# A change to a kernel

A Trainium2 kernel in raw Bass. Each change is traced through the code before it is run; then its result is given, and at the end why.

## The inputs

The reference program's inputs, by name, type and shape:

~~~text
L0_attn_hidden_state: float32 [2, 512, 256]
L0_attn_ln_w: float32 [256]
L0_attn_ln_b: float32 [256]
L0_attn_Wk: float32 [256, 256]
L0_attn_Wv: float32 [256, 256]
L0_attn_Wr: float32 [256, 256]
L0_attn_Wo: float32 [256, 256]
L0_attn_mix_k: float32 [256]
L0_attn_mix_v: float32 [256]
L0_attn_mix_r: float32 [256]
L0_attn_time_decay: float32 [256]
L0_attn_current_token_weight: float32 [256]
L0_ffn_router_w: float32 [256, 16]
L0_ffn_router_b: float32 [16]
L0_ffn_expert_w: float32 [256, 256]
L0_ffn_expert_b: float32 [256]
L1_attn_Wq: float32 [256, 256]
L1_attn_Wk: float32 [256, 256]
L1_attn_Wv: float32 [256, 256]
L1_attn_Wb: float32 [256, 16]
L1_attn_Wo: float32 [256, 256]
L1_attn_conv_q: float32 [4]
L1_attn_conv_k: float32 [4]
L1_attn_conv_v: float32 [4]
L1_attn_onorm_w: float32 [16]
L1_ffn_w12: float32 [8, 256, 256]
L1_ffn_w3: float32 [8, 256, 128]
L1_ffn_router_w: float32 [8, 256]
L1_ffn_expert_bias: float32 [8]
L1_ffn_sw1: float32 [1024, 256]
L1_ffn_sw2: float32 [1024, 256]
L1_ffn_sw3: float32 [256, 1024]
~~~

## The kernel

This version passes the check below. Parts that the changes do not touch are left out, as marked.

~~~python
from contextlib import ExitStack
import concourse.bass as bass
from concourse import mybir
F32 = mybir.dt.float32
F32R = mybir.dt.float32r
U32 = mybir.dt.uint32
ALU = mybir.AluOpType
ACT = mybir.ActivationFunctionType
AX_X = mybir.AxisListType.X
P = 128
B, T, D = 2, 512, 256
N = B * T
NT = N // P
TB = T // P
C = D // P
LN_EPS = 1e-5
class Core:
# ... lines 18 to 65 left out
    def late_weights(self, ins):
        sb = self.sb
        E, self.SH = 8, 1024 // P
# ... lines 69 to 78 left out
        self.router = sb("router", [E, D])
# ... lines 80 to 83 left out
        self.ffn_loads = [
# ... lines 85 to 89 left out
            (self.router[:], ins["L1_ffn_router_w"]),
# ... lines 91 to 96 left out
    def turn_groups(self, pe, groups, banks):
        for n in groups:
            if n >= len(banks):
                pe.wait_ge(self.sem("ffn_w_replaced"), n - len(banks) + 1)
            for i, tile in enumerate(self.all_tiles()[n]):
                last = self.nc.tensor.transpose(self.ps[:, banks[n % len(banks)], i * P:(i + 1) * P], tile,
                                                self.ident[:])
            last.then_inc(self.sem("ffn_w_turned"), 1)
    def keep_groups(self, act, groups, banks):
        for n in groups:
            act.wait_ge(self.sem("ffn_w_turned"), n + 1)
            self.nc.scalar.copy(four_tiles(self.all_tiles()[n]), self.ps[:, banks[n % len(banks)], :]
# ... lines 109 to 118 left out
    def up_tiles(self, k):
        SH, a0, groups = self.SH, 4 * k, []
        for which in range(2):
            for c in range(C):
                cols = slice(c * P, (c + 1) * P)
                if a0 < SH:
                    groups.append([(self.sw1, self.sw2)[which][:, a, cols] for a in range(a0, a0 + 4)])
                else:
                    groups.append([self.w12[:, 2 * (a - SH) + which, cols] for a in range(a0, a0 + 4)])
# ... lines 128 to 192 left out
    def __init__(self, core, name="ln"):
# ... lines 194 to 258 left out
def time_mixing(core, ins):
    nc, sem, norm, x = core.nc, core.sem, core.norm, core.x
    KEY, VALUE, GATE, OUT = range(4)
    with ExitStack() as own:
        def sb(name, shape):
            return own.enter_context(nc.sbuf_tensor(name, shape, F32))
# ... lines 265 to 278 left out
        xs = sb("xs", [P, C, B, T + 1])
        diff = sb("diff", [P, C, B, T])
        mixed = sb("mixed", [P, C, B, T])
        k = sb("k", [P, C, B, T])
        v = sb("v", [P, C, B, T])
        r = sb("r", [P, C, B, T])
        top = sb("top", [P, C, B, T + 1])
        num = sb("num", [P, C, B, T + 1])
        den = sb("den", [P, C, B, T + 1])
        ea = sb("ea", [P, C, B, T])
        mixed_v = sb("mixed_v", [P, C, T])
# ... lines 290 to 294 left out
        WARM_PER_TILE = 5, 3
# ... lines 296 to 313 left out
        after = core.norm_after
        ps = core.ps
# ... lines 316 to 319 left out
        with nc.Block() as block:
            @block.sync
            def _(sp):
# ... lines 323 to 335 left out
            def _(pool):
                made = sem("pool_made")
                nc.gpsimd.memset(core.ident[:], 0.0).then_inc(made, 1)
                pool.wait_ge(made, 1)
                nc.gpsimd.affine_select(out=core.ident[:], in_=core.ident[:], compare_op=ALU.not_equal, fill=1.0,
# ... lines 341 to 358 left out
            def _(pe):
                pe.wait_ge(sem("pool_made"), 2)
                pe.wait_ge(vec_in, 7 * 16)
                nc.tensor.transpose(ps[:, 4, 0:7 * C], vec_rows[:], core.ident[0:7 * C, 0:7 * C]).then_inc(vec_turned, 1)
                def turn_weight(i):
                    pe.wait_ge(w_in[i], 16)
                    for h in range(C):
                        for o in range(C):
                            last = nc.tensor.transpose(ps[:, i, h * D + o * P:h * D + (o + 1) * P],
                                                       w_nat[:, i, o, h * P:(h + 1) * P], core.ident[:])
                    last.then_inc(w_turned, 1)
                def turn_rows(b):
                    for c in range(C):
                        for t in range(TB):
                            pe.wait_ge(xl_ready, b * TB + t + 1)
                            last = nc.tensor.transpose(ps[:, 4 + 2 * b + c, t * P:(t + 1) * P],
                                                       xl[:, b * TB + t, c * P:(c + 1) * P], core.ident[:])
# ... lines 376 to 385 left out
                def project(i, b):
# ... lines 387 to 393 left out
                    for o in range(C):
                        out = ps[:, bank_of[i] + 2 * b + o, :]
                        for c in range(C):
# ... lines 397 to 401 left out
                            else:
                                nc.tensor.matmul(out, w_t[:, i, c, cols], xs[:, c, b, 1:], start=c == 0, stop=False)
                                last = nc.tensor.matmul(out, w_prev[:, i - 1, c, cols], xs[:, c, b, :T], start=False,
# ... lines 405 to 409 left out
                def add_rows(b):
                    for t in tiles_of[b][::2]:
                        nc.tensor.matmul(ps[:, t // 2, :], core.ident[:], xn[:, t:t + 2, :].rearrange("p t d -> p (t d)"),
# ... lines 413 to 430 left out
                def stay_warm(bank, count=WARM_PER_TILE[0]):
                    for n in range(count):
                        nc.tensor.transpose(ps[:, bank, 0:P], core.ident[:], core.ident[:])
# ... lines 434 to 449 left out
            def _(act):
# ... lines 451 to 460 left out
                nc.scalar.copy(vec[:].rearrange("p i c -> p (i c)"), ps[:, 4, 0:7 * C]).then_inc(vec_kept, 1)
# ... lines 462 to 471 left out
                def keep_weight(i):
                    act.wait_ge(w_turned, i + 1)
                    if i in (KEY, OUT):
                        nc.scalar.copy(w_t[:, i].rearrange("p c o -> p (c o)"), ps[:, i, :]).then_inc(w_kept, 1)
# ... lines 476 to 482 left out
                def keep_projected(i, dst, b, o, kept):
                    first = 4 if i == KEY else 0
                    act.wait_ge(proj, C * (B * i + b) + o + 1)
                    nc.scalar.copy(dst[:, o, b, :], ps[:, first + 2 * b + o, :]).then_inc(kept, 1)
# ... lines 487 to 491 left out
                nc.scalar.copy(w_plain[:].rearrange("p c o -> p (c o)"), ps[:, VALUE, :])
# ... lines 493 to 528 left out
                def gates(b):
                    a(warm[:, 2 + 2 * b:3 + 2 * b], core.ones[:, 0:1], ACT.Sigmoid)
                    for o in range(C):
                        act.wait_ge(proj, C * (B * GATE + b) + o + 1)
                        a(r[:, o, b, :], ps[:, 4 + 2 * b + o, :], ACT.Sigmoid).then_inc(r_kept, 1)
# ... lines 534 to 551 left out
            def _(dve):
# ... lines 553 to 594 left out
                def mix_keys(b):
                    for c in range(C):
                        last = V.scalar_tensor_tensor(mixed[:, c, b], diff[:, c, b], vec[:, MIX_K, c:c + 1],
                                                      xs[:, c, b, :T], ALU.mult, ALU.add)
                    last.then_inc(mix_ready, 1)
                for b in range(B):
                    dve.wait_ge(xs_ready, C * (b + 1))
                    link(V.tensor_tensor(diff[:, :, b], xs[:, :, b, 1:], xs[:, :, b, :T], ALU.subtract))
                    mix_keys(b)
                for c in range(C):
                    last = V.scalar_tensor_tensor(mixed_v[:, c], diff[:, c, 0], vec[:, MIX_V, c:c + 1],
                                                  xs[:, c, 0, :T], ALU.mult, ALU.add)
# ... lines 607 to 616 left out
                def weights(b):
                    for c in range(C):
                        dve.wait_ge(k_kept, C * b + c + 1)
                        last = V.tensor_tensor_scan(top[:, c, b, 1:], decay[:, c:c + 1].to_broadcast([P, T]),
# ... lines 621 to 623 left out
                    for c in range(C):
                        V.scalar_tensor_tensor(diff[:, c, b], k[:, c, b], vec[:, BONUS, c:c + 1], top[:, c, b, :T],
# ... lines 626 to 637 left out
                def divisor(b):
                    dve.wait_ge(bonus_exp, b + 1)
                    V.tensor_tensor(ed[:, :, b], ea[:, :, b], den[:, :, b, :T], ALU.add).then_inc(den_ready, 1)
                def dividend(b):
                    link(V.tensor_tensor(mixed[:, :, b], ea[:, :, b], v[:, :, b], ALU.mult))
                    link(V.tensor_tensor(diff[:, :, b], mixed[:, :, b], num[:, :, b, :T], ALU.add))
# ... lines 644 to 704 left out
def expert_choice(core, ins, places):
    nc, sem, norm, x, ps = core.nc, core.sem, core.norm, core.x, core.ps
    after = core.norm_after
    E = 16
# ... lines 709 to 712 left out
    STAY_WARM, WARM_PER_TILE, WARM_TILES = (21, 10), 4, 6
# ... lines 714 to 718 left out
    with ExitStack() as own:
        def sb(name, shape):
            return own.enter_context(nc.sbuf_tensor(name, shape, F32))
# ... lines 722 to 724 left out
        low = sb("logit_max", [P, NT])
# ... lines 726 to 768 left out
        with nc.Block() as block:
            @block.tensor
            def _(pe):
                def stay_warm(bank, count):
                    for _ in range(count):
                        nc.tensor.transpose(ps[:, bank, 0:P], core.ident[:], core.ident[:])
                stay_warm(LATE_BANKS[1], STAY_WARM[0])
                for b in range(B):
                    pe.wait_ge(xf_ready, (b + 1) * TB // 2)
                    pe.wait_ge(sem("head_on_act"), (b + 1) * TB // 2)
                    for c in range(C):
                        for t in range(TB):
                            last = nc.tensor.transpose(ps[:, 2 * b + c, t * P:(t + 1) * P],
                                                       xf[:, b * TB + t, c * P:(c + 1) * P], core.ident[:])
# ... lines 783 to 800 left out
                for half in range(HALF):
                    last = nc.tensor.transpose(probs_t[:, half * P:(half + 1) * P],
                                               probs[:, half].rearrange("p q e -> p (q e)"), core.ident[:])
# ... lines 804 to 824 left out
                stay_warm(PROB_BANK, STAY_WARM[1])
# ... lines 826 to 828 left out
                for j in range(TB // 2):
                    pe.wait_ge(sem("head_on_act"), NT // 2 + B * (j + 1))
                    for c in range(C):
                        for b in range(B):
                            at = (c * B + b) * P
                            last = nc.tensor.transpose(ps[:, places.x_banks[j], at:at + P],
                                                       rows[:, b * TB + j, c * P:(c + 1) * P], core.ident[:])
                    last.then_inc(sem("xa_turned"), 1)
            @block.gpsimd
            def _(pool):
# ... lines 839 to 853 left out
                link(nc.gpsimd.tensor_copy(to_quarters[:].rearrange("p (q j) -> p q j", q=QUARTERS),
                                           core.ident[0:PAD, 0:PAD].unsqueeze(1).to_broadcast([PAD, QUARTERS, PAD])))
# ... lines 856 to 864 left out
            def _(act):
                after.head_on_act(act, core.ln_eps[:], x, xf, range(1, NT, 2))
                for c in range(C):
                    act.wait_ge(xf_turned, C + c + 1)
                    nc.scalar.copy(xf_t[:, c, T:], ps[:, C + c, :]).then_inc(xf_kept, 1)
                act.wait_ge(core.w_in, core.w_in_total)
                for to, source in projections(0):
                    nc.scalar.copy(to, source).then_inc(w_hi_kept, 1)
# ... lines 873 to 903 left out
            def _(dve):
# ... lines 905 to 909 left out
                for c in range(C):
                    dve.wait_ge(xf_turned, c + 1)
                    V.tensor_copy(xf_t[:, c, 0:T], ps[:, c, :]).then_inc(xf_first_kept, 1)
                V.memset(probs[:], 0.0)
                for n, ((to, source), (high, _)) in enumerate(zip(projections(1), projections(0))):
                    dve.wait_ge(w_hi_kept, n + 1)
                    last = V.tensor_tensor(to, source, high, ALU.subtract)
# ... lines 917 to 922 left out
                link(V.tensor_reduce(low[:], logits[:], AX_X, ALU.max))
                V.tensor_tensor(logits[:], logits[:], per_tile(low[:]), ALU.subtract).then_inc(exp_in, 1)
# ... lines 925 to 959 left out
                def choose():
                    link(V.tensor_scalar(tied[:], probs_t, least[:, 0:1], None, ALU.is_equal))
                    V.tensor_tensor_scan(rank[:], core.ones[:, 0:1].to_broadcast([P, HALF * P]), tied[:], 0.0,
                                         ALU.mult, ALU.add).then_inc(ties_counted, 1)
                    link(V.tensor_copy(left[:], probs_t))
                    V.scalar_tensor_tensor(over[:], left[:], least[:, 0:1], left[:], ALU.is_gt, ALU.mult)
                    V.tensor_scalar(own_least[:], core.own_strand[:], least[:, 0:1], None, ALU.mult)
                    dve.wait_ge(limit_and_g, 1)
                    V.tensor_copy(limit[:], ps[:, PICK_BANK, 0:1]).then_inc(chosen_ready, 1)
                    dve.wait_ge(chosen_ready, 1)
                    V.scalar_tensor_tensor(tied[:], rank[:], limit[:, 0:1], tied[:], ALU.is_le, ALU.mult) \
                        .then_inc(chosen_ready, 1)
                quarter_lists()
                least_chosen()
                choose()
# ... lines 975 to 1008 left out
def delta_attention(core, ins, places):
    nc, sem, norm, x, ps, ident = core.nc, core.sem, core.norm, core.x, core.ps, core.ident
# ... lines 1011 to 1013 left out
    NCH = T // CH
# ... lines 1015 to 1017 left out
    STAY_WARM = 8
# ... lines 1019 to 1025 left out
    with outer:
# ... lines 1027 to 1041 left out
        KEYS, QUERIES = 1, 2
        def of(g, which):
            return 2 * g + which
# ... lines 1045 to 1059 left out
        with stage:
# ... lines 1061 to 1072 left out
            ROW_BANKS, QK_BANK, V_BANK, K_BANK, Q_BANK = (0, 1), 2, 3, 4, 5
# ... lines 1074 to 1087 left out
            with nc.Block() as block:
                @block.gpsimd
                def _(pool):
# ... lines 1091 to 1095 left out
                def _(pe):
                    core.turn_groups(pe, core.turned_ahead, ROW_BANKS)
                    def turn_x(j):
                        pe.wait_ge(xa_ready, j - REST[0] + 1)
                        pe.wait_ge(sem("head_on_act"), NT // 2 + TB + j - REST[0] + 1)
                        for c in range(C):
                            for b in range(B):
                                at = (c * B + b) * P
                                last = nc.tensor.transpose(ps[:, X_BANKS[j], at:at + P],
                                                           xa[:, b * TB + j, c * P:(c + 1) * P], ident[:])
                        last.then_inc(x_turned, 1)
                    def project(k):
# ... lines 1108 to 1114 left out
                        for i, (ci, wp, xp) in enumerate(passes):
                            own = x_r[:, xp, ci, b * T + j * P:b * T + (j + 1) * P]
                            for bank, cols in ((QK_BANK, slice(0, 2 * D)), (V_BANK, slice(2 * D, PROJ))):
                                last = nc.tensor.matmul(ps[:, bank, 0:cols.stop - cols.start], own,
# ... lines 1119 to 1121 left out
                    def convolve(n):
                        j, m = n // GROUP, n % GROUP
                        bank = ROW_BANKS[n % 2]
# ... lines 1125 to 1130 left out
                        for which in range(3):
                            out = slice(which * P, (which + 1) * P)
                            for q in range(G):
                                b, c = q // C, q % C
                                cols = slice(which * D + c * P, which * D + (c + 1) * P)
                                last = nc.tensor.matmul(ps[strand[q], bank, out],
                                                        core.conv[:, 1 + which, m * CH:(m + 1) * CH],
                                                        rows_in[:, (B * j + b) % SLOTS, cols], start=True,
                                                        stop=m > 0 or j == 0, skip_group_check=True)
                            if m == 0 and j:
                                for q in range(G):
                                    b, c = q // C, q % C
                                    cols = slice(which * D + c * P, which * D + (c + 1) * P)
                                    last = nc.tensor.matmul(ps[q * CH:q * CH + TAPS - 1, bank, out],
                                                            core.conv[:, 1 + which, P:P + TAPS - 1],
# ... lines 1146 to 1156 left out
                    def turn(g, part):
                        bank, which = ((K_BANK, 1), (Q_BANK, 0))[part - KEYS]
# ... lines 1159 to 1163 left out
                        for i in range(GROUP):
                            last = nc.tensor.transpose(ps[:, bank, i * P:(i + 1) * P],
                                                       features(qkv[:, g * GROUP + i, which]), ident[:])
                        last.then_inc(kq_turned, 1)
                    def stay_warm(count):
                        for _ in range(count):
                            nc.tensor.transpose(ps[:, V_BANK, 0:P], ident[:], ident[:])
# ... lines 1171 to 1200 left out
                    nc.tensor.transpose(ps[:, BETA_BANK, P:2 * P], beta[:].rearrange("p n h -> p (n h)"), ident[:]) \
# ... lines 1202 to 1205 left out
                def _(act):
                    a = nc.scalar.activation
                    normed = core.norm_after
                    def keep_high(j):
                        act.wait_ge(x_turned, j + 1)
                        nc.scalar.copy(x_places[:, HI, :, :, j], ps[:, X_BANKS[j], :].rearrange("p (c b i) -> p c b i", c=C, b=B)) \
# ... lines 1212 to 1220 left out
                    def keep_rows(k):
# ... lines 1222 to 1224 left out
                        nc.scalar.copy(rows_in[:, k % SLOTS, 0:2 * D], ps[:, QK_BANK, :]).then_inc(rows_on_act, 1)
                    def keep_keys(g):
                        act.wait_ge(kq_turned, of(g, KEYS))
                        nc.scalar.copy(k_t[:, g * GROUP:(g + 1) * GROUP].rearrange("p n q i -> p (n q i)"),
                                       ps[:, K_BANK, :]).then_inc(kq_kept, 1)
                    def keep_queries(g):
                        act.wait_ge(kq_turned, of(g, QUERIES))
                        nc.scalar.copy(qkv_rows[:, g * GROUP:(g + 1) * GROUP, 0],
                                       ps[:, Q_BANK, :].rearrange("p (n f) -> p n f", n=GROUP)).then_inc(kq_kept, 1)
                    def keep_gram(g):
                        act.wait_ge(gram_done, g + 1)
                        to, rows = gram_rows(n_t, g, GRAM_BANKS[g])
                        nc.scalar.copy(to, rows).then_inc(gram_kept, 1)
# ... lines 1238 to 1271 left out
                    a(beta[:].rearrange("p (j m) h -> p m j h", m=GROUP),
                      ps[:, BETA_BANK, 0:P].rearrange("p (m j h) -> p m j h", m=GROUP, j=TB), ACT.Sigmoid) \
                        .then_inc(beta_done, 1)
                    act.wait_ge(beta_on_pe, 2)
                    nc.scalar.copy(beta_t[:], ps[:, BETA_BANK, P:2 * P])
                    act.wait_ge(gram_done, GROUPS)
                    to, rows = gram_rows(n_t, GROUPS - 1, GRAM_BANKS[GROUPS - 1])
                    nc.scalar.copy(to[:, 0], rows[:, 0])
                    keep_queries(3)
                @block.vector
                def _(dve):
# ... lines 1283 to 1321 left out
                    def scale_rows(g, which):
                        own = slice(g * GROUP, (g + 1) * GROUP)
                        rows = qkv_rows[:, own, which].rearrange("p n (h d) -> p n h d", d=DK)
                        V.tensor_tensor(rows, rows, ss[:, own, which * HH:(which + 1) * HH].unsqueeze(3)
# ... lines 1326 to 1376 left out
        ALONE, STAY_WARM = 4, 14
# ... lines 1378 to 1390 left out
        after = core.norm_after
# ... lines 1392 to 1408 left out
        ws_done, u_ready, ku_done, state_ready = (
            [sem(f"{name}_{b}") for b in range(B)] for name in ("ws_done", "u_ready", "ku_done", "state_ready"))
# ... lines 1411 to 1436 left out
        def summed_rows(run, start, stop, width):
            first, _, own, bank, at = run
            size = (run[1] - first) * G * own
            return (ps[:, bank, at:at + size].rearrange("p (i q c) -> p i q c", q=G, c=own)
# ... lines 1441 to 1447 left out
        with nc.Block() as block:
            @block.tensor
            def _(pe):
                cols = n_t[:].rearrange("p n h i -> p (n h) i")
                for k in range(QUADS):
                    for i in range(ROWS):
                        last = nc.tensor.transpose(ps[:, k, i * P:(i + 1) * P], cols[:, :, k * ROWS + i], ident[:])
                    last.then_inc(n_turned, 1)
                def turn_rows(k, bank, rows):
                    for i, r in enumerate(rows):
                        last = nc.tensor.transpose(ps[:, bank, i * P:(i + 1) * P], inv[:, r].rearrange("p q c -> p (q c)"),
                                                   ident[:])
# ... lines 1460 to 1466 left out
                def sum_terms(j):
# ... lines 1468 to 1470 left out
                    for run in runs:
# ... lines 1472 to 1474 left out
                        last = nc.tensor.matmul(summed_rows(run, start, run[1], j + 1), ident[:],
# ... lines 1476 to 1488 left out
                def stay_warm(count):
                    for _ in range(count):
                        nc.tensor.transpose(ps[:, TURN_BANKS[0], 0:P], ident[:], ident[:])
                pe.wait_ge(nm_kept, QUADS)
                query_gram(0)
                stay_warm(STAY_WARM)
# ... lines 1495 to 1529 left out
                def turn_parts(p):
# ... lines 1531 to 1533 left out
                    for i in range(2):
                        for a in range(HG):
                            at = (i * HG + a) * P
                            last = nc.tensor.transpose(ps[:, T_BANKS[p % 2], at:at + P], y_part[:, p % 2, i, a], ident[:])
                    last.then_inc(wu_turned, 1)
                def turn_w(p):
# ... lines 1540 to 1544 left out
                    for i in range(2):
                        last = nc.tensor.transpose(ps[:, W_BANKS[p % 2], i * P:(i + 1) * P], wu[:, 0, 2 * p + i], ident[:])
                    last.then_inc(w_turned, 1)
                def idle_turns(bank, count):
                    for _ in range(count):
                        nc.tensor.transpose(ps[:, bank, 0:P], ident[:], ident[:])
# ... lines 1551 to 1597 left out
                def turn(g):
                    pe.wait_ge(on_ready, g + 1)
                    for q in range(G):
                        last = nc.tensor.transpose(ps[:, OUT_BANKS[g], q * P:(q + 1) * P],
                                                   o[:, g % 2, q * P:(q + 1) * P], ident[:])
# ... lines 1603 to 1650 left out
            def _(act):
# ... lines 1652 to 1662 left out
                nc.scalar.copy(diagonal, beta_t[:].rearrange("p (q i) -> p q i", q=G)).then_inc(diagonal_set, 1)
# ... lines 1664 to 1669 left out
                def keep_qk(g):
                    act.wait_ge(qk_done, g + 1)
                    to, rows = gram_rows(qk_t, g, Q_GRAM_BANKS)
                    nc.scalar.copy(to, rows).then_inc(qk_kept, 1)
# ... lines 1674 to 1678 left out
                for which, part in enumerate((K_, V_)):
                    nc.scalar.copy(key_value[:, :, :, which], qkv[:, :, part - 1]).then_inc(pairs_ready, 1)
# ... lines 1681 to 1689 left out
                def keep_inverted(p):
# ... lines 1691 to 1694 left out
                    nc.scalar.copy(to, rows).then_inc(y_on[0], 1)
                def keep_parts(p):
                    act.wait_ge(wu_turned, p + 1)
                    to, rows = parts_rows(p)
                    nc.scalar.copy(to, rows).then_inc(parts_on[1], 1)
                def keep_w(p):
                    act.wait_ge(w_turned, p + 1)
                    to, rows = w_rows(p)
                    nc.scalar.copy(to, rows).then_inc(w_on[0], 1)
# ... lines 1704 to 1710 left out
                def spread_u(n):
# ... lines 1712 to 1715 left out
                    for b in range(B):
                        act.wait_ge(u_ready[b], n + 1)
                        for q in strands_of[b]:
                            nc.scalar.copy(u_place[strand[q], n % U_SLOTS, :, q, :],
# ... lines 1720 to 1729 left out
                def keep_turned(g):
# ... lines 1731 to 1733 left out
                    nc.scalar.copy(o_t[:, g % 2], ps[:, OUT_BANKS[g], :]).then_inc(ot_kept, 1)
# ... lines 1735 to 1769 left out
            def _(pool):
# ... lines 1771 to 1779 left out
                g_.tensor_scalar(minus_ident, ident[:], -1.0, 0.0, ALU.mult, ALU.add).then_inc(minus_made, 1)
# ... lines 1781 to 1796 left out
            def _(dve):
# ... lines 1798 to 1952 left out
def expert_mixture(core, ins, out):
    nc, sem, norm, x, ps, ident = core.nc, core.sem, core.norm, core.x, core.ps, core.ident
    E = 8
# ... lines 1956 to 1962 left out
    with ExitStack() as own:
        def sb(name, shape, dt=F32):
            return own.enter_context(nc.sbuf_tensor(name, shape, dt))
# ... lines 1966 to 1972 left out
        router_t = sb("router_t", [P, C, E])
        scores = sb("scores", [P, NT, E])
# ... lines 1975 to 1990 left out
        hidden_r = sb("hidden_r", [P, 2, 2, T], F32R)
        hidden = core.third[:, 0:4 * T].rearrange("p (a t) -> p a t", a=4)
        xm_t = core.third[:, 0:4 * T].rearrange("p (c n) -> p c n", c=C)
        gated = core.third[:, 4 * T:6 * T].rearrange("p (a t) -> p a t", a=2)
        spare = core.third[:, 6 * T:]
# ... lines 1996 to 1998 left out
        both, upto_tile = (spare[:, P + k * NT * E:P + (k + 1) * NT * E].rearrange("p (e t) -> p e t", e=E)
                           for k in (2, 3))
# ... lines 2001 to 2007 left out
        after = core.norm_after
        xm_ready, xm_turned, xm_kept = sem("xm_ready"), sem("xm_turned"), sem("xm_kept")
        kept_act, kept_dve = sem("ffn_w_kept"), sem("ffn_w_kept_dve")
        scores_done, scores_kept = sem("scores_done"), sem("scores_kept")
# ... lines 2012 to 2014 left out
        xm_hi_kept, xm_lo_kept, hidden_hi, hidden_lo = (sem("xm_hi_kept"), sem("xm_lo_kept"), sem("hidden_hi"),
# ... lines 2016 to 2025 left out
        def quad(k):
            tiles_, a0 = core.up_tiles(k), 4 * k
            groups_ = []
            for which in range(2):
                for c in range(C):
                    if a0 < SH:
                        places = [(gate_r, up_r)[which][:, part, c, a0:a0 + 4, :] for part in (HI, LO)]
                    else:
                        places = [routed_up[:, part, c, a0 - SH:a0 - SH + 4, which * P:(which + 1) * P]
                                  for part in (HI, LO)]
                    groups_.append((tiles_[C * which + c], [four(ap) for ap in places]))
# ... lines 2037 to 2041 left out
        AHEAD, PER_STEP = 8, (0, 2, 2, 2, 2, 2, 3, 3)
# ... lines 2043 to 2050 left out
        COUNT_STEP, PLACE_STEP, WEIGH_STEP, LOAD_STEPS = 1, 1, 5, (5, 6, 7)
        def groups_of(step):
            start = AHEAD + sum(PER_STEP[:step])
            return range(start, start + PER_STEP[step]) if step < len(PER_STEP) else ()
        def shared(n):
            return n + 1 if n < EARLY else n + 1 + SLOTS
        def tile(j):
            return EARLY + j + 1
        def up_bank(n):
            if n > EARLY and (n - EARLY) % 2:
                return 0
            return 4 + 2 * ((n - EARLY) % 2)
        def summed(t):
            return ps[:, t // 2, t % 2 * D:(t % 2 + 1) * D]
        def turned_rows(j):
            return ps[:, j % 2, 0:D]
        def ups(n):
            return 2 * (n + 1) if n < EARLY else 2 * (n + 1) + SLOTS
        def up_tile(j):
            return 2 * EARLY + j + 1
# ... lines 2071 to 2107 stand in the diff
                                                skip_group_check=True)
                    last.then_inc(scores_done, 1)
                def up(n):
                    b, a = n // SH, n % SH
                    bank = up_bank(n)
                    pe.wait_ge(xm_lo_kept, C * (b + 1))
                    if n >= 2:
                        pe.wait_ge(prod_ready, shared(n - 2))
                    if n == EARLY:
                        pe.wait_ge(prod_ready, tile(SLOTS - 1))
                    if n == EARLY + 1:
# ... lines 2119 to 2137 stand in the diff
                                                    hidden_r[:, n % 2, hp, t * P:(t + 1) * P],
                                                    down_r[:, wp, a, :], start=a == 0 and i == 0 and t % 2 == 0,
                                                    stop=a == SH - 1 and i == len(PRODUCTS) - 1,
                                                    skip_group_check=True)
                        if n == STEPS - 1 and t == 1:
                            last.then_inc(down_done, 1)
                    last.then_inc(down_done, 1)
                def combine(t):
                    pe.wait_ge(results_in[t // 2], 16 * 4)
                    pe.wait_ge(kept_act, SHARES_MADE)
                    for k in range(2):
                        last = nc.tensor.matmul(summed(t), shares[:, k, t - TB],
                                                found[:, k, t], start=False, stop=True, skip_group_check=True)
                    return last
                expert = {}
                def own_experts(start, stop):
                    pe.wait_ge(routed, OWNED)
                    _, loaded = nc.values_load_multi_w_load_instructions(
# ... lines 2156 to 2158 left out
                def turn_rows(j):
                    if j in ROW_PARTS:
                        pe.wait_ge(rows_in[ROW_PARTS.index(j)], 16)
                    if j >= 2:
                        pe.wait_ge(xm_lo_kept, KEPT_LO + j - 1)
                    else:
                        pe.wait_ge(xm_ready, Y_READY + 2 * (j + 1))
                    for c in range(C):
                        last = nc.tensor.transpose(turned_rows(j)[:, c * P:(c + 1) * P], rows[:, j, c * P:(c + 1) * P],
                                                   ident[:])
                    last.then_inc(xm_turned, 1)
                def up_routed(j):
                    pe.wait_ge(xm_lo_kept, KEPT_LO + j + 1)
# ... lines 2172 to 2174 left out
                    for i, (c, wp, xp) in enumerate((c, *parts) for c in range(C) for parts in PRODUCTS):
                        last = nc.tensor.matmul(ps[:, 4 + j % 2, 0:2 * P], rows_t[j % 2][:, xp, c],
                                                routed_up[:, wp, c, bass.DynSlice(expert[j], 1), :], start=i == 0,
                                                stop=i == C * len(PRODUCTS) - 1)
                    last.then_inc(up_done, 1)
                def turn_hidden(j):
                    pe.wait_ge(prod_ready, tile(j))
                    if j:
                        pe.wait_ge(hidden_lo, tile(j - 1))
                    nc.tensor.transpose(ps[:, 6, 0:P], routed_hidden[:, j % 3], ident[:]).then_inc(scores_done, 1)
                def down_routed(j):
                    pe.wait_ge(hidden_lo, tile(j))
                    if j:
                        pe.wait_ge(rows_kept, j)
                    for i, (wp, hp) in enumerate(PRODUCTS):
                        last = nc.tensor.matmul(ps[:, 7, 0:D], routed_t[j % 2][:, hp],
# ... lines 2191 to 2200 stand in the diff
                        down(n - LAG)
                    if n in LOAD_STEPS:
                        own_experts(8 * LOAD_STEPS.index(n), min(8 * LOAD_STEPS.index(n) + 8, SLOTS))
                for n in range(EARLY - LAG, EARLY - 1):
                    down(n)
                down(EARLY - 1)
                for j in range(SLOTS + 2):
                    if j < SLOTS:
                        turn_rows(j)
                    if 1 <= j <= SLOTS:
                        up_routed(j - 1)
                    if j >= 3:
                        turn_hidden(j - 3)
                    if j >= 4:
                        down_routed(j - 4)
                up(EARLY)
                turn_hidden(SLOTS - 1)
                for n in range(EARLY + 1, STEPS + LAG):
                    if n < STEPS:
                        up(n)
                    if n - LAG == STEPS - 1:
                        combine(TB)
                        combine(TB + 1)
                    if n - LAG >= EARLY:
                        down(n - LAG)
                combine(NT - 2)
                combine(NT - 1).then_inc(down_done, 1)
            @block.scalar
            def _(act):
                a = nc.scalar.activation
                def high_weights(n):
                    nc.scalar.copy(groups[n][1][HI], four_tiles(groups[n][0])).then_inc(kept_act, 1)
                after.head_on_act(act, core.ln_eps[:], x, xm, range(1, NT, 2))
                act.wait_ge(xm_turned, ROUTER)
                nc.scalar.copy(router_t[:].rearrange("p c e -> p (c e)"), ps[:, 3, 0:C * E]).then_inc(xm_kept, 1)
# ... lines 2236 to 2247 stand in the diff
                    act.wait_ge(up_done, ups(n) - 1)
                    if n >= 2:
                        act.wait_ge(prod_ready, shared(n - 2))
                    a(gated[:, n % 2, :], ps[:, up_bank(n), :], ACT.Silu).then_inc(silu_ready, 1)
                def high(n):
                    act.wait_ge(prod_ready, shared(n))
                    if n >= 2:
                        act.wait_ge(down_done, shared(n - 2))
                    nc.scalar.copy(hidden_r[:, n % 2, HI, :], hidden[:, n % 4, :]).then_inc(hidden_hi, 1)
                def high_rows(j):
                    act.wait_ge(xm_turned, ROUTER + TURNED + j + 1)
                    nc.scalar.copy(rows_t[j % 2][:, HI], turned_rows(j).rearrange("p (c f) -> p c f", c=C)) \
                        .then_inc(xm_hi_kept, 1)
                def silu_routed(j):
                    act.wait_ge(up_done, up_tile(j))
                    a(gated[:, j % 2, 0:P], ps[:, 4 + j % 2, 0:P], ACT.Silu).then_inc(silu_ready, 1)
                def high_routed(j):
                    act.wait_ge(scores_done, HIDDEN_TURNED + j + 1)
                    nc.scalar.copy(routed_t[j % 2][:, HI], ps[:, 6, 0:P]).then_inc(hidden_hi, 1)
                def keep_rows(j):
                    act.wait_ge(down_done, tile(j))
# ... lines 2269 to 2283 stand in the diff
                    if j < SLOTS:
                        high_rows(j)
                    if 1 <= j <= SLOTS:
                        silu_routed(j - 1)
                    if j == SLOTS + 2:
                        silu(EARLY)
                    if 3 <= j < SLOTS + 3:
                        high_routed(j - 3)
                    if j >= 4:
                        keep_rows(j - 4)
                for n in range(EARLY + 1, STEPS):
                    silu(n)
                    high(n - 1)
                    if n == SHARES_STEP:
                        act.wait_ge(results_out, 16 * (1 + len(RESULT_PARTS)))
                        for k in range(2):
                            for t in range(TB):
                                a(shares[:, k, t], ident[:], ACT.Copy, scale=share[:, k, TB + t:TB + t + 1]) \
                                    .then_inc(kept_act, 1)
                high(STEPS - 1)
                for b in range(B):
# ... lines 2305 to 2307 left out
                    for t in range(b * TB, (b + 1) * TB):
                        a(x[:, t], x[:, t], ACT.Identity, bias=norm.shift[:, t:t + 1]).then_inc(scores_kept, 1)
            @block.sync
            def _(sp):
# ... lines 2312 to 2327 left out
            def _(pool):
# ... lines 2329 to 2336 left out
                        nc.gpsimd.indirect_dma_start(core.rows_dram, bass.IndirectOffsetOnAxis(slots[:, k, t:t + 1], 0),
                                                     xm[:, t, :], None).then_inc(rows_out, 16)
                pool.wait_ge(results_out, 16 * (1 + len(RESULT_PARTS)))
                for t in range(NT):
                    for k in range(2):
                        nc.gpsimd.indirect_dma_start(found[:, k, t, :], None, core.results_dram,
                                                     bass.IndirectOffsetOnAxis(slots[:, k, t:t + 1], 0)) \
                            .then_inc(results_in[t // 2], 16)
            @block.vector
            def _(dve):
                V = nc.vector
                link = chain(dve, sem("dve_order"), core.dve_count)
                after.head_on_dve(dve, link)
                for t in range(0, NT, 2):
                    after.normalize_tile(x, xm, t).then_inc(xm_ready, 1)
                def low_weights(n):
# ... lines 2353 to 2358 stand in the diff
                    for c in range(C):
# ... lines 2360 to 2367 stand in the diff
                def choose():
                    dve.wait_ge(scores_kept, 1)
                    link(V.tensor_tensor(select[:], scores[:], core.expert_bias[:].unsqueeze(1).to_broadcast([P, NT, E]),
                                         ALU.add))
                    for t in range(NT):
                        last = V.max(best[:, t, :], select[:, t, :])
                    link(last)
                    for t in range(NT):
                        last = V.max_index(where[:, t, :], best[:, t, :], select[:, t, :])
                    link(last)
                    link(V.tensor_copy(where_f[:], where[:]))
                    number = core.numbers[:, 0:E].unsqueeze(1).to_broadcast([P, NT, E])
                    V.tensor_tensor(first[:], number, where_f[:, :, 0:1].to_broadcast([P, NT, E]), ALU.is_equal)
                    link(V.tensor_tensor(second[:], number, where_f[:, :, 1:2].to_broadcast([P, NT, E]), ALU.is_equal))
                    dve.wait_ge(sem("masks_order"), masks_made)
                    V.tensor_tensor(both.rearrange("p e t -> p t e"), first[:], second[:], ALU.add).then_inc(routed, 1)
                def place_tokens():
                    dve.wait_ge(scores_done, 2)
# ... lines 2386 to 2404 left out
                def weigh():
                    for k, chosen in enumerate((first, second)):
                        link(V.tensor_tensor(chosen[:], chosen[:], scores[:], ALU.mult))
# ... lines 2408 to 2419 left out
                def low(n):
                    dve.wait_ge(hidden_hi, shared(n))
                    V.tensor_tensor(hidden_r[:, n % 2, LO, :], hidden[:, n % 4, :], hidden_r[:, n % 2, HI, :],
                                    ALU.subtract).then_inc(hidden_lo, 1)
                def low_rows(j):
                    dve.wait_ge(xm_hi_kept, TURNED + j + 1)
                    V.tensor_tensor(rows_t[j % 2][:, LO], turned_rows(j).rearrange("p (c f) -> p c f", c=C),
                                    rows_t[j % 2][:, HI], ALU.subtract).then_inc(xm_lo_kept, 1)
                def product_routed(j):
                    dve.wait_ge(silu_ready, tile(j))
                    if j >= 3:
                        dve.wait_ge(scores_done, HIDDEN_TURNED + j - 2)
# ... lines 2432 to 2450 left out
                def roots(b):
                    norm.inverse_std(dve, link, of_batch[b])
                    norm.shift_by_mean(of_batch[b]).then_inc(norm.var_ready, 1)
                def add(t):
                    dve.wait_ge(scores_kept, X_SHIFTED + t + 1)
                    V.scalar_tensor_tensor(x[:, t], y[:, t] if t < TB else summed(t), norm.inv[:, t:t + 1], x[:, t],
                                           ALU.mult, ALU.add) \
                        .then_inc(x_ready, 1)
                def finish_first(part):
                    if part == 0:
                        for t in range(TB):
                            last = norm.tile_stats(y, t)
                        link(last)
                        gather(0)
                    elif part == 1:
                        roots(0)
# ... lines 2467 to 2483 stand in the diff
                        weigh()
                low(EARLY - 1)
                keep_first()
                for j in range(SLOTS + 3):
                    if j < SLOTS:
                        low_rows(j)
                    if 1 <= j <= SLOTS:
                        product_routed(j - 1)
                    if j == SLOTS + 2:
                        product(EARLY)
                    if j >= 3:
                        low_routed(j - 3)
                for n in range(EARLY + 1, STEPS):
                    product(n)
                    low(n - 1)
                    for t in COMBINED.get(n, ()):
# ... lines 2500 to 2508 left out
                low(STEPS - 1)
# ... lines 2510 to 2517 left out
def sandwich(nc, ins, out):
    with ExitStack() as ctx:
        core = Core(nc, ctx)
        core.x = core.sb("x", [P, NT, D])
        core.ident = core.sb("ident", [P, P])
        core.ones = core.sb("ones", [P, P])
        core.ln_eps = core.sb("ln_eps", [P, 1])
        core.l2_eps = core.sb("l2_eps", [P, 1])
        core.ps = ctx.enter_context(nc.psum_tensor("ps", [P, 8, 512], F32))
        core.norm = Norm(core)
        core.norm_after = Norm(core, "ln_after")
        core.dve_count, core.pool_count = [0], [0]
# ... lines 2530 to 2542 left out
def kernel(**inputs):
# ... lines 2544 to 2554 left out
    out = nc.dram_tensor("out_0_dram", (B, T, D), F32, kind="ExternalOutput").ap()
# ... lines 2556 to 2558 left out
~~~

## The check

Each version is built for the chip and then run in the instruction-level simulator with its race detector on. The run must end, and the outputs must be finite and agree with the reference within bounds. A version can fail by a data race, a semaphore race, a deadlock, NaN or inf, wrong values, a read of memory that it has not written, or a refusal by the build. The simulator fills memory that was never written with NaN and refuses most reads of bytes that still belong to an earlier tile.

## Change 1, to the kernel above

~~~diff
--- before.py
+++ after.py
@@ -2071,37 +2071,37 @@
         COMBINED = {STEPS - 4: (0, 1), STEPS - 3: (2, 3)}
         shares = core.stored[:, 0:2 * TB * P].rearrange("p (k t f) -> p k t f", k=2, t=TB)
         SHARES_STEP, SHARES_MADE = STEPS - 4, len(groups) + 2 * TB
-        ROUTER, TURNED, KEPT_LO = 1, B * C, B * C + C
+        ROUTER, TURNED, KEPT_LO = 1, B * C, B * C
+        SCORE_BANK, STAY_WARM = 7, 14
         Y_READY, HIDDEN_TURNED, X_SHIFTED = NT // 2, 2, 1
         with nc.Block() as block:
             @block.tensor
             def _(pe):
                 for c in range(C):
-                    last = nc.tensor.transpose(ps[:, 3, c * E:(c + 1) * E], core.router[:, c * P:(c + 1) * P],
-                                               ident[0:E, 0:E])
+                    last = nc.tensor.transpose(ps[:, SCORE_BANK, c * E:(c + 1) * E],
+                                               core.router[:, c * P:(c + 1) * P], ident[0:E, 0:E])
                 last.then_inc(xm_turned, 1)
+                for _ in range(STAY_WARM):
+                    nc.tensor.transpose(ps[:, SCORE_BANK - 1, 0:P], ident[:], ident[:])
                 for b in range(B):
                     pe.wait_ge(xm_ready, (b + 1) * TB // 2)
                     pe.wait_ge(sem("head_on_act"), NT + TB // 2 + (b + 1) * TB // 2)
                     for c in range(C):
-                        if b and c:
-                            pe.wait_ge(xm_kept, ROUTER)
                         for t in range(TB):
                             last = nc.tensor.transpose(ps[:, 2 * b + c, t * P:(t + 1) * P],
                                                        xm[:, b * TB + t, c * P:(c + 1) * P], ident[:])
                         last.then_inc(xm_turned, 1)
-                def score():
-                    for t in range(NT):
-                        if t == 0:
-                            pe.wait_ge(xm_kept, ROUTER + C)
-                        if t == TB:
-                            pe.wait_ge(xm_lo_kept, KEPT_LO)
+                def score(b):
+                    pe.wait_ge(xm_kept, ROUTER + C * (b + 1))
+                    for t in range(b * TB, (b + 1) * TB):
                         for c in range(C):
-                            last = nc.tensor.matmul(ps[:, 0, t * E:(t + 1) * E], xm_t[:, c, t * P:(t + 1) * P],
+                            last = nc.tensor.matmul(ps[:, SCORE_BANK, t * E:(t + 1) * E], xm_t[:, c, t * P:(t + 1) * P],
                                                     router_t[:, c, :], start=c == 0, stop=c == C - 1)
-                    last.then_inc(scores_done, 1)
+                    if b == B - 1:
+                        last.then_inc(scores_done, 1)
                 def count():
                     pe.wait_ge(routed, CHOSEN)
+                    pe.wait_ge(xm_lo_kept, KEPT_LO)
                     for k, weights in enumerate((core.ones[:], upto_own)):
                         last = nc.tensor.matmul(ps[:, 2, k * NT * E:(k + 1) * NT * E], weights,
                                                 flat(both), start=k == 0, stop=k == 1,
@@ -2119,19 +2119,21 @@
                         pe.wait_ge(xm_lo_kept, KEPT_LO + SLOTS)
                     for which, w in enumerate((gate_r, up_r)):
                         pe.wait_ge(*kept(quads[a // 4][C * which + C - 1]))
+                        if bank + which == SCORE_BANK:
+                            pe.wait_ge(scores_kept, 1)
                         for i, (c, wp, xp) in enumerate((c, *parts) for c in range(C) for parts in PRODUCTS):
                             last = nc.tensor.matmul(ps[:, bank + which, :], w[:, wp, c, a, :],
                                                     xm_r[:, xp, c, b * T:(b + 1) * T], start=i == 0,
                                                     stop=i == C * len(PRODUCTS) - 1)
                         last.then_inc(up_done, 1)
+                        if n == 0 and which == 0:
+                            score(1)
                         if n == EARLY + 1:
                             down_routed(SLOTS - 2 + which)
                 def down(n):
                     b, a = n // SH, n % SH
                     pe.wait_ge(hidden_lo, shared(n))
                     pe.wait_ge(*kept(pairs[a // 2][0]))
-                    if n == 0:
-                        pe.wait_ge(scores_kept, 1)
                     for t in range(TB):
                         for i, (wp, hp) in enumerate(PRODUCTS):
                             last = nc.tensor.matmul(summed(b * TB + t),
@@ -2191,10 +2193,9 @@
                                                 routed_down[:, wp, bass.DynSlice(expert[j], 1), :], start=i == 0,
                                                 stop=i == len(PRODUCTS) - 1)
                     last.then_inc(down_done, 1)
+                score(0)
                 for n in range(EARLY):
                     up(n)
-                    if n == 0:
-                        score()
                     if n == COUNT_STEP:
                         count()
                     if n >= LAG:
@@ -2236,12 +2237,17 @@
                 for b in range(B):
                     for n in range(2 * b, 2 * b + 2):
                         high_weights(n)
+                    if b:
+                        for c in range(C):
+                            act.wait_ge(xm_turned, ROUTER + C * b + c + 1)
+                            nc.scalar.copy(xm_t[:, c, T:], ps[:, C * b + c, :]).then_inc(xm_kept, 1)
                     for c in range(C):
                         act.wait_ge(xm_turned, ROUTER + C * b + c + 1)
+                        act.wait_ge(xm_kept, ROUTER + C * b + c + 1)
                         nc.scalar.copy(xm_r[:, HI, c, b * T:(b + 1) * T], ps[:, C * b + c, :]).then_inc(xm_hi_kept, 1)
-                for c in range(C):
-                    act.wait_ge(xm_lo_kept, c + 1)
-                    nc.scalar.copy(xm_t[:, c, 0:T], ps[:, c, :]).then_inc(xm_kept, 1)
+                act.wait_ge(scores_done, 1)
+                a(scores[:].rearrange("p t e -> p (t e)"), ps[:, SCORE_BANK, 0:NT * E], ACT.Sigmoid) \
+                    .then_inc(scores_kept, 1)
                 for n in (4, 5):
                     high_weights(n)
                 def silu(n):
@@ -2269,15 +2275,13 @@
                     nc.scalar.copy(rows[:, j], ps[:, 7, 0:D]).then_inc(rows_kept, 1)
                 for n in range(EARLY):
                     silu(n)
-                    if n == 0:
+                    if n == 1:
+                        high(0)
                         for k in range(6, AHEAD):
                             high_weights(k)
-                        act.wait_ge(scores_done, 1)
-                        a(scores[:].rearrange("p t e -> p (t e)"), ps[:, 0, 0:NT * E], ACT.Sigmoid) \
-                            .then_inc(scores_kept, 1)
                     for k in groups_of(n):
                         high_weights(k)
-                    if n >= 1:
+                    if n >= 2:
                         high(n - 1)
                 high(EARLY - 1)
                 for j in range(SLOTS + 4):
@@ -2353,6 +2357,9 @@
                     dve.wait_ge(kept_act, n + 1)
                     V.tensor_tensor(groups[n][1][LO], four_tiles(groups[n][0]), groups[n][1][HI], ALU.subtract) \
                         .then_inc(kept_dve, 1)
+                for c in range(C):
+                    dve.wait_ge(xm_turned, ROUTER + c + 1)
+                    V.tensor_copy(xm_t[:, c, 0:T], ps[:, c, :]).then_inc(xm_kept, 1)
                 for b in range(B):
                     for n in range(2 * b, 2 * b + 2):
                         low_weights(n)
@@ -2360,8 +2367,6 @@
                         dve.wait_ge(xm_hi_kept, C * b + c + 1)
                         V.tensor_tensor(xm_r[:, LO, c, b * T:(b + 1) * T], ps[:, C * b + c, :],
                                         xm_r[:, HI, c, b * T:(b + 1) * T], ALU.subtract).then_inc(xm_lo_kept, 1)
-                for c in range(C):
-                    V.tensor_copy(xm_t[:, c, T:], ps[:, C + c, :]).then_inc(xm_lo_kept, 1)
                 V.tensor_scalar(steps_128[:], core.numbers[:, 0:E], float(P), None, ALU.mult)
                 V.tensor_scalar(not_first[:], core.numbers[:, 0:NT].unsqueeze(1).to_broadcast([P, E, NT]), 1.0, None,
                                 ALU.min)
@@ -2467,17 +2472,18 @@
                     else:
                         for t in range(TB):
                             add(t)
-                for n in range(4, AHEAD):
-                    low_weights(n)
+                choose()
                 dve.wait_ge(scores_done, 1)
                 for n in range(EARLY):
                     product(n)
                     if n == 0:
-                        choose()
+                        low_weights(4)
+                    if n:
+                        low(n - 1)
                     if n == PLACE_STEP:
                         place_tokens()
-                    if n:
-                        low(n - 1)
+                        for k in range(5, AHEAD):
+                            low_weights(k)
                     for k in groups_of(n):
                         low_weights(k)
                     if n == WEIGH_STEP:
~~~

### Trace

1. Hunks in order.
- Constants: KEPT_LO goes from 6 to 4; SCORE_BANK = 7 and STAY_WARM = 14 are new.
- PE head: the router transposes move from bank 3 to bank 7, 14 idle transposes go to bank 6, and the `xm_kept` wait before bank 3 is removed. `score(b)` is split by batch, writes bank 7 and waits on `xm_kept` for 3 and then 5. `count` gains `xm_lo_kept >= 4`.
- PE `up`: a `scores_kept` wait precedes bank 7, and `score(1)` runs inside `up(0)`. `down(0)` loses its `scores_kept` wait. `score(0)` precedes the loop.
- ACT: the second-half `xm_t` copies come before the HI copies, each HI copy gets an `xm_kept` wait, the sigmoid comes early, and groups 6 and 7 move to n == 1, behind high(0).
- DVE: the first-half `xm_t` copies come early and increment `xm_kept`; the later copies that incremented `xm_lo_kept` go; `choose` and `low_weights` are reordered.

2. Sizes: B = C = 2, TB = 4, NT = 8, E = 8, T = 512. The router fills bank 7 columns 0..15 and the scores fill columns 0..63. Each output stays within one bank. VectorE reads PSUM and writes SBUF in the new copy, which is legal.

3. Could `score(0)` overwrite router columns in bank 7 before ACT reads them? It waits for `xm_kept >= 3`. The increments are R (ACT, router), D0 and D1 (DVE), A0 and A1 (ACT, batch 1). A0 follows ACT's own batch-0 wait for 3, so the first three are exactly R, D0 and D1. The overwrite is ordered. `score(1)` waits for all 5.

4. Is `xm_t` complete for each score? D0 and D1 write columns 0..511 for both c, read by t = 0..3. A0 and A1 write 512..1023, read by t = 4..7. Both waits above cover them.

5. Bank 0 has three readers: D0, ACT HI and DVE LO. HI waits `act.wait_ge(xm_kept, ROUTER + C * b + c + 1)`, which is 2 for c = 0 and needs D0 at least. LO waits on `xm_hi_kept`. For bank 1 the wait is 3, which needs D1. In batch 1 both the `xm_t` copy and HI are on ACT; the waits of 4 and 5 cover A0 and A1, and LO follows `xm_hi_kept` 3 and 4. No two engines meet in a bank.

6. `down(0)` lost its wait. The scores are no longer in bank 0, and `up(0)` has already waited for `xm_lo_kept >= 2`, after every reader of banks 0 and 1. `count` writes bank 2 after `xm_lo_kept >= 4`, the last LO read. These removals close.

7. Bank 7 in `up`: by `up_bank`, the steps below EARLY alternate between banks 4 and 6, and where it is 6, which = 1 gives bank 7 and meets `pe.wait_ge(scores_kept, 1)`. The sigmoid is finished. Bank 6 holds only PE idle transposes before that.

8. `hidden` shares bytes with `xm_t`. Does product(0) overwrite them under `score(1)`? DVE still has `dve.wait_ge(scores_done, 1)` before the products, and `scores_done` first rises after the last matmul of `score(1)`. It is protected.

9. Is there a cycle? PE `up(0)` needs `xm_lo_kept` 2 and groups 0 and 1 before `score(1)`. `score(1)` needs ACT batch 1, which needs only PE transposes and the batch-0 D copies. ACT then waits for `scores_done`, emits the sigmoid, and high-rounds groups 4 and 5. DVE `choose` gets `scores_kept`. `up(1)` proceeds, silu(1) and product(1) follow, ACT high(0) feeds DVE low(0), and `count` feeds `place_tokens`. Nothing printed waits on itself.

10. Counts. `xm_lo_kept` now gets four increments before the rows, so KEPT_LO = 4 agrees. ACT issues high groups in order 4,5 then 6,7 then 8,9; DVE issues 4 at n = 0, then 5,6,7, then 8,9. high(0) runs at n = 1 and high(1) at n = 2, so no step is missed.

11. The remaining question is `xm_kept` itself, which now takes increments from two engines. R is incremented by ACT's router copy, which waits for `xm_turned >= 1`. D0 and D1 come from DVE after `xm_turned` 2 and 3. The removed PE line `pe.wait_ge(xm_kept, ROUTER)` also gated only a batch-1 transpose, so nothing orders R against D0 or D1.

12. The ACT wait for c = 0 asks for 2. It can be met by R with D0, or by D0 with D1 while R is still in flight. Does ACT's program order put R first? R was issued earlier on ACT, with weight copies between, but no line waits for its completion. The Trainium skill's PSUM page says a sequencer instruction waits only for prior instructions to be dispatched, not completed. The wait therefore does not establish R.

13. Is the data harmed? Either set contains D0, which the HI copy needs, and the next wait of 3 needs all of R, D0 and D1. The values stay right; what remains is a wait of 2 that different increments can meet. In places the kernel keeps a semaphore per engine: `kept_act` and `kept_dve`, `xf_kept` and `xf_first_kept`, `xm_ready` and `head_on_act`.

14. Weighing: banks, overlays, counts and the order of steps all close. The one open place is the wait of 2 on `xm_kept` with unordered R, D0 and D1 from ACT and DVE. It exists on every run as a missing order, and is met before any later use. The forecast is a semaphore race, with real doubt, because ACT queue order may be taken as settling R.

Verdict before the run: it fails with a semaphore race (chance of passing: 42 in 100).

### Result

The version failed with a data race.

~~~text
PsumBankConflict: PSUM bank conflict (core 0): PE WRITE(ps) and the earlier Activation READ(ps) both use PSUM bank 3, partitions 0-31, and nothing orders them: the earlier instruction is Activation instruction #342 and engine PE is only synchronized with Activation instructions through #341.
Prior Instruction I-6248 : ACT TensorCopy wait:S[xm_turned]>=1 out=[dt.float32@router_t_set:[[16, 128], [1, 16]]] in=[dt.float32@ps_set+1536:[[4096, 128], [1, 16]]]  update:S[xm_kept]++1
Current Instruction I-4577 :  PE Matmult out=[dt.float32@ps_set+1536:[[4096, 128], [1, 128]]] in=[dt.float32@ident_set:[[128, 128], [1, 128]], dt.float32@xm_set+1152:[[2048, 128], [1, 128]]] start_tensor_calc=True stop_tensor_calc=True is_transpose=True tile_size=(128, 128) tile_position=(0, 0) 
  F
~~~

## Trying a fix

Offset 1536 is 3 * 512, bank 3. Activation #342 is the router copy, still reading `ps[:, 3, 0:C * E]`; the change moved the router transposes to `SCORE_BANK` but not this copy. The PE write takes xm offset 1152 = 4 * 256 + 128: t = 4, c = 1, batch 1. With the `ROUTER` wait removed, PE knows Activation only through #341. The copy would also read no router values. It must read bank 7, where `score(0)` already waits for three increments; restoring the PE wait would leave the wrong source. The message ends in a cut line. A separate weakness, from steps 11 to 13, is ACT's wait for 2: the second DVE copy's increment follows neither the wait nor the router copy's increment. Waiting for the batch total, 3 then 5, removes it.

~~~diff
--- before.py
+++ after.py
@@ -2234,5 +2234,5 @@
                 after.head_on_act(act, core.ln_eps[:], x, xm, range(1, NT, 2))
                 act.wait_ge(xm_turned, ROUTER)
-                nc.scalar.copy(router_t[:].rearrange("p c e -> p (c e)"), ps[:, 3, 0:C * E]).then_inc(xm_kept, 1)
+                nc.scalar.copy(router_t[:].rearrange("p c e -> p (c e)"), ps[:, SCORE_BANK, 0:C * E]).then_inc(xm_kept, 1)
                 for b in range(B):
                     for n in range(2 * b, 2 * b + 2):
@@ -2244,5 +2244,5 @@
                     for c in range(C):
                         act.wait_ge(xm_turned, ROUTER + C * b + c + 1)
-                        act.wait_ge(xm_kept, ROUTER + C * b + c + 1)
+                        act.wait_ge(xm_kept, ROUTER + C * (b + 1))
                         nc.scalar.copy(xm_r[:, HI, c, b * T:(b + 1) * T], ps[:, C * b + c, :]).then_inc(xm_hi_kept, 1)
                 act.wait_ge(scores_done, 1)
~~~

The router copy now reads what PE turned, and bank 7 is not rewritten before `xm_kept` reaches 3. Bank 3 has no router reader left. The waits for 3 and 5 count every increment issued up to them, and DVE's two copies need only `xm_turned` 2 and 3, so no cycle arises. The risk left is a hidden fault in left-out lines, such as an overlay in `core.third` or the earlier `choose`; it weighs moderately. Chance of passing: 83 in 100.

The patched version passed the check.

The pass confirms that the two edits together clear the check; the patched version was not run on a chip. Reading bank 7 cures the fault. The first edit was not tested alone, so whether the wait of 2 would have been reported is not proven. It adds an order: ACT's batch-0 HI copy for c = 0 now also waits for the DVE copy of bank 1.

## Why change 1 failed

The rule that decides the case, from the message and the Trainium skill's PSUM page, is that two engines may not use one bank and quadrant unordered. Before the change, PE's `if b and c: pe.wait_ge(xm_kept, ROUTER)` kept it off bank 3 until the router copy had finished.

A chip would be harmed too. Overlapping accesses raise `PSUM_COLLISION` by the skill page. Even without overlap, `router_t` takes bank 3's contents instead of the router, so the scores would be wrong (not run).

The trace in hindsight. Step 1 noted that the router transposes move to bank 7 and that the bank 3 wait goes, but no step looked up the reader. Step 3 declared the overwrite of the router columns ordered, assuming that ACT reads bank 7. Step 5's "No two engines meet in a bank" left the router copy out. Step 11 said that the removed wait "gated only a batch-1 transpose": that transpose writes bank 3, the very conflict. Step 13's "The values stay right" is false as well, because `router_t` is copied from a bank that no longer receives the router, and so is step 14's claim that the banks close and that the wait of 2 is the one open place.

The forecast semaphore race on `xm_kept`, fed by ACT and DVE, was neither reported nor excluded: the first run stopped before it could settle the point, and the patched version no longer has the wait of 2. Its wait for 3 counts the router copy and both DVE copies, ACT's own two copies are issued only after that wait, and the wait for 5 counts all five, so both engines may go on feeding `xm_kept`.

To carry over. When a producer's PSUM bank is renumbered, find every reader of the old bank, including lines the diff leaves alone. For each wait removed with it, name the access it protected and check that this access has really left the bank.
